# Graph network with edge attention and mean aggregation over 100000 edges

A Trainium2 kernel in raw Bass, and a series of changes to it. Each change is traced through the code, then its result is given.

The kernel runs in raw engine streams ordered by named semaphores in `S`; on the vector engine, `link` increments `S["v"]` and waits for it before the next instruction. Edges are scattered by destination and by source into record lists, while a bitonic sort over `[128, 2048]` fp32 keys, with tensor-engine transposes between its passes, groups edges by destination chunk and source chunk. Each key packs destination chunk, source chunk, destination position and source position into one integer, less `KEYOFF` so that its magnitude stays below 2^24. From the sorted keys the vector engine builds one-hots, the tensor engine multiplies them into 128 by 128 count matrices, and the sync queue stores these in `mt` and reloads them for three mean-aggregation rounds. Attention steps with 4 and 8 heads run as software pipelines over groups of eight tiles, with two- and four-slot rings guarded by semaphore counts.

## The inputs

The reference program's inputs, by name, type and shape:

~~~text
x: float32 [3125, 64]
src: int32 [100000]
dst: int32 [100000]
edge_attr_64: float32 [100000, 64]
L0_gnn_Wl: float32 [64, 64]
L0_gnn_Wr: float32 [64, 64]
L0_gnn_att: float32 [1, 4, 16]
L0_gnn_W1: float32 [64, 128]
L0_gnn_b1: float32 [64]
L0_gnn_W2: float32 [64, 64]
L0_gnn_b2: float32 [64]
L1_gnn_W1: float32 [192, 64]
L1_gnn_b1: float32 [64]
L1_gnn_W2: float32 [192, 64]
L1_gnn_b2: float32 [64]
L2_gnn_W: float32 [64, 128]
L2_gnn_b: float32 [64]
L3_gnn_W_att: float32 [64, 512]
L3_gnn_att_src: float32 [8, 64]
L3_gnn_att_dst: float32 [8, 64]
L3_gnn_bias_att: float32 [64]
L3_gnn_W1: float32 [64, 128]
L3_gnn_b1: float32 [128]
L3_gnn_W2: float32 [128, 64]
L3_gnn_b2: float32 [64]
L3_gnn_ln1_g: float32 [64]
L3_gnn_ln1_b: float32 [64]
L3_gnn_ln2_g: float32 [64]
L3_gnn_ln2_b: float32 [64]
~~~

## The kernel

This version passes the check below. Parts that the changes do not touch are left out, as marked.

~~~python
import concourse.bass as bass
from concourse import mybir
from contextlib import ExitStack
import numpy as np
N, D, E = 3125, 64, 100000
P = 128
NC = -(-N // P)
NF = N // P
NR = N - NF * P
NP = NC * P
EP = 125
EC = E // EP
GT = 8
NG = E // (GT * P) + NC
NT = NG * GT
assert NG % 4 == 2 and NG <= P
NG0 = 2 * NG
SG = EC // (2 * GT)
HT = GT // 2
SR = NG // 4
ST = EC // (4 * HT) - SR
MID = (NG - 10) // 4
assert MID >= ST + 2 and (SR + ST) * 4 * HT == EC
REC = D + 2
EPS, SLOPE = 1e-5, 0.2
PM, DENC = 256, 448
VA = 5
BIG = 1e30
H0, H3 = 4, 8
LG = 11
SW = 1 << LG
KEYOFF = 13 << 20
KEYINF = (NC << 20) + P
BT = 16
NB = 93
MT = NB * BT
CJ = NC + 3
NFIL = NC * CJ
KP = 80
assert E // P + NC * NC + 3 * NC <= MT
def build(nc, t, out):
    F, I, U, BF = mybir.dt.float32, mybir.dt.int32, mybir.dt.uint32, mybir.dt.bfloat16
    ALU, ACT, AX = mybir.AluOpType, mybir.ActivationFunctionType, mybir.AxisListType.X
    ctx = ExitStack()
    with ctx:
        def sb(name, shape, dt=F):
            return ctx.enter_context(nc.sbuf_tensor(name, shape, dt))
        def ps(name, shape):
            return ctx.enter_context(nc.psum_tensor(name, shape, F))
        def sem(name):
            return ctx.enter_context(nc.semaphore(name))
        rec = nc.dram_tensor("rec_dram", (P * NT, REC), F).ap()
        recv = rec.rearrange("(p t) f -> p t f", p=P)
        slist = nc.dram_tensor("slist_dram", (P * NT, 2), F).ap()
        slv = slist.rearrange("(p t) f -> p t f", p=P)
        tab = [nc.dram_tensor(f"tab{k}_dram", (NP, w), F).ap() for k, w in ((0, D), (1, D + H3))]
        mt = nc.dram_tensor("mt_dram", (NB, P, BT * P), BF).ap()
# ... lines 58 to 69 left out
        ctab = sb("ctab", [1, 2 * NG], I)
        jtab = sb("jtab", [1, MT], I)
        pidx_i = sb("pidx_i", [P, 8], I)
        kcol = sb("kcol", [P, 1])
        sgn = sb("sgn", [P, 8])
        pads = sb("pads", [NC, 128])
        arena = sb("arena", [P, 13312])
        arena2 = sb("arena2", [P, 6628])
        def cols(k, dt=F):
            v = arena[0:EP, k * EC:(k + 1) * EC]
            return v if dt == F else v.bitcast(dt)
        key_i = [cols(0, I), cols(1, I)]
        idf = [cols(2), cols(3)]
# ... lines 83 to 88 left out
        low_i = cols(15, I)
        iota_i = arena2[:, 2 * NG:2 * NG + P].bitcast(I)
        gmat = arena2[0:NC, 0:2 * NG].rearrange("p (l t) -> p l t", l=2)
        rowidx = [arena2[0:EP, 512 + l * EC:512 + (l + 1) * EC].bitcast(U) for l in range(2)]
        V3 = sb("V3", [P, GT, H3, D])
        V3f = V3[:].rearrange("p t h d -> p (t h d)")
        at = [H3 * D]
        def under_V3(parts, *shape):
            size = int(np.prod(shape))
            at[0] += size
            names = "abc"[:len(shape)]
            return V3f[0:parts, at[0] - size:at[0]].rearrange(f"p ({' '.join(names)}) -> p {' '.join(names)}", **dict(zip(names, shape)))
        slraw = under_V3(P, NT, 2)
        blank = under_V3(P, GT, REC)
# ... lines 103 to 106 left out
        tcol = sb("tcol", [NC, 2])
        t128 = sb("t128", [NC, 2, EP])
        endc = sb("endc", [NC, 2])
        sst = sb("sst", [EP, 4, HT, 2])
        rowst = sb("rowst", [EP, 4, GT], U)
        pdum = sb("pdum", [P, 2])
        vdum = sb("vdum", [1, 4])
        G = sb("G", [P, 4, GT, D + H3])
        oh = sb("oh", [P, 4, GT, P])
        ohb = sb("ohb", [P, 2, GT, P], BF)
        ohT = sb("ohT", [P, 2, GT, P], BF)
        pen = sb("pen", [P, 2, GT, P], BF)
        jst = sb("jst", [P, 4, GT], U)
        work = sb("work", [P, GT, D])
        mne = sb("mne", [P, GT * H3])
        sc = sb("sc", [P, 2, GT * H3])
        rem = sb("rem", [P, GT * H3])
        part = sb("part", [P, 2, GT, 3, H3], BF)
        sT = sb("sT", [3 * H3, 2, GT * P], BF)
        sel0 = sb("sel0", [3 * H0, H0, P], BF)
        sel3 = sb("sel3", [3 * H3, H3, P], BF)
        mx = sb("mx", [P, 2, H3])
        mn = sb("mn", [P, 2, H3])
        mnr = sb("mnr", [P, H3])
        mnp = sb("mnp", [P, 2, 3 * H3], BF)
        cr = sb("cr", [P, 2, H3])
        w = sb("w", [P, 2, GT * H3])
        V0 = sb("V0", [P, 2, GT, H0, D // H0 + 1])
        junk = sb("junk", [P, 2, GT * P], BF)
        ohf_ = oh[:].rearrange("p r t n -> p (r t n)")
        SB_ = [G[:].rearrange("p r t f -> p (r t f)")[:, 0:SW], ohf_[:, 0:SW]]
        bkoh = ohf_.bitcast(BF)[0:EP, :].rearrange("p (q f) -> p q f", q=2)[:, :, 0:2 * KP * NC].rearrange("p q (l c b) -> p q l c b", l=2, b=NC)
        KI = ohf_[:, 0:MT].bitcast(I)
        KI2 = ohf_[:, SW:SW + MT].bitcast(I)
        SL = G[:].rearrange("p r t f -> p (r t f)").bitcast(BF)[:, 0:MT]
        DL = G[:].rearrange("p r t f -> p (r t f)").bitcast(BF)[:, MT:2 * MT]
        mst = ohf_.bitcast(BF)[:, 2 * SW:4 * SW].rearrange("p (q f) -> p q f", q=2)
        Dg = junk[0:NC].rearrange("p q f -> p (q f)").bitcast(F)[:, 0:NFIL]
        kfm_i = arena2[:, 2200:2200 + NFIL].bitcast(I)
        itab = arena2[0:1, 2112:2112 + MT // 4].bitcast(I)
        kfm = arena2[:, 2200:2200 + NFIL]
        mring = ohf_.bitcast(BF).rearrange("p (r t n) -> p r t n", r=4, n=P)
        hsp = V3f.bitcast(BF)[:, 0:NC * 3 * D]
        hspv = hsp.rearrange("p (c k d) -> p c k d", k=3, d=D)
        X = sb("X", [P, NC, D])
        Hn = sb("Hn", [P, NC, D])
        M = sb("M", [P, NC * H3])
        AS = sb("AS", [P, NC, 2 * H3])
        Dn = arena2[:, 0:NC * H3]
        rden, rden0 = (arena2[:, k * NC * H3:(k + 1) * NC * H3].rearrange("p (c h) -> p c h", h=H3) for k in (2, 3))
        b1c0 = sb("b1c0", [D, 1]); b1c3 = sb("b1c3", [2 * D, 1])
        st = sb("st", [P, 4, NC])
        invdeg = sb("invdeg", [P, NC])
        hasin = sb("hasin", [P, NC])
        nbr_r = sb("nbr_r", [P, NC, D])
        deg = sb("deg", [P, NC])
        def area(k, n=1):
            return arena[:, k * NC * D:(k + n) * NC * D]
        GL = area(0).rearrange("p (c d) -> p c d", d=D)
        GR = area(3).rearrange("p (c d) -> p c d", d=D)
        NRT = area(1, 2)[0:D, :]
        CAT = area(4, 2).rearrange("p (c d) -> p c d", d=2 * D)
        T = area(6, 2)
        XC = arena2[:, 3328:3328 + NC * D].rearrange("p (c d) -> p c d", d=D)
        SQ = arena2[:, 3328 + NC * D:3328 + 2 * NC * D].rearrange("p (c d) -> p c d", d=D)
        A0 = arena2[:, 3328 + NC * D:3328 + NC * D + NC * H0 * (D // H0 + 1)]
        T2 = area(4, 2)
        own = {H0: area(4, 2).bitcast(BF)[:, 0:NC * 3 * D], H3: arena2[:, 4 * NC * H3:4 * NC * H3 + NC * 3 * H3 // 2].bitcast(BF)}
        TT = [ohT[:, q].rearrange("p t n -> p (t n)").bitcast(F) for q in range(2)]
        TB3 = arena[:, 0:NC * (D + H3)].rearrange("p (c d) -> p c d", d=D + H3)
        OUTN = XC
        acc3 = arena[:, 0:NC * H3 * D]
        wraw = sb("wraw", [D, 7 * D])
        WT = sb("WT", [P, 5, D])
        W1a = sb("W1a", [P, 2, D]); W1b = sb("W1b", [D, 2, D])
        Wp = sb("Wp", [P, 4, D])
        watt = V3[0:D, 0].rearrange("p h d -> p (h d)")
        attsd = ohT[0:D].rearrange("p q t d -> p (q t d)").bitcast(F).rearrange("p (s f) -> p s f", s=2)
        Asd = sb("Asd", [D, 2, H3])
        F1 = sb("F1", [D, 2 * D]); F2 = sb("F2", [2 * D, D])
        attb = sb("attb", [P, D])
        bias = sb("bias", [1, 5, D])
        lnb = sb("lnb", [P, 5, D])
        acc = ps("acc", [P, 4 * 512])
        accw = ps("accw", [P, 512])
        pu = ps("pu", [P, 512])
        pt = ps("pt", [P, 1024])
        ptb = pt[:, 0:512].bitcast(BF)
        psT = pt[:, 512:1024].bitcast(BF)
        names = """iota sel rcp jdone const keys v cnt tot tcol end gm ct ctab rows blank fill attr0 attr1 recst pd scat0 scat1 sst
            sscat0 sscat1 sscat2 sscat3 rob rld0 rld1 rld2 rld3 roh rmm vl slist x wts wtp wtc lnv lns tsrc tp tc lin ev tb up upc xp
            aoh aohf atr aoht apen aown au asp ast asc abc amx amn amp acr apm ad aw av aag aA
            doh dohf dtr doht dpen down du dsp dst dsc dbc dmx dmn dmp dcr dpm dd dw dv dva dag dA
            dden ddn coh cmm init3
            fac ftp ftc fmm out
            bk bkm pdg pbc srt stp moh mmm mev mo0 mo1 ml0 ml1 ml2 ml3 pix""".split()
        names += [f"{x}{k}{r}" for x in "ad" for k in "jg" for r in range(4)]
        S = {x: sem("s_" + x) for x in names}
        attr_v = t["edge_attr_64"].rearrange("(p j) d -> p j d", p=EP)
        block = ctx.enter_context(nc.Block())
        def ring_slot(a, r):
            slot = (a.r + r * NB) % 4
            return slot, (len(range(slot, r * NB, 4)) + a.turn + 1) * 16
        def pairs(eng, n, body):
            for q in range(2):
                body(0, q, True)
            with eng.Fori(1, n) as i:
                for q in range(2):
                    body(i, q, False)
        class Group:
            def __init__(self, i, t):
                self.g, self.r, self.q, self.turn = i * 4 + t, t % 4, t % 2, i + t // 4
        def after(eng, which, val):
            if not (isinstance(val, int) and val <= 0):
                eng.wait_ge(which, val)
        def quads(eng, n, body, begin=0, end=None):
            if begin == 0:
                for t in range(4):
                    body(Group(0, t))
            turns = n // 4 if end is None else end
            if turns > max(begin, 1):
                with eng.Fori(max(begin, 1), turns) as i:
                    for t in range(4):
                        body(Group(i, t))
            if end is None:
                for t in range(n % 4):
                    body(Group(n // 4, t))
        def pipe(eng, n, step, part=1, between=None, extra=None):
            def at(i, t, all_in=False):
                step(*[Group(i, t + d) if all_in or 0 <= 4 * i + t + d < n else None for d in (2, 1, 0, -1)])
            turns = (n - 2) // 4
            for t in range(-2, 4):
                at(0, t)
                if extra and t >= 0:
                    extra(0, t)
            if part > 1:
                with eng.Fori(1, part) as i:
                    for t in range(4):
                        at(i, t, True)
                        if extra:
                            extra(i, t)
            if between:
                between()
            with eng.Fori(part, turns) as i:
                for t in range(4):
                    at(i, t, True)
            for t in range(4 * turns, n + 1):
                at(0, t)
        @block.sync
        def _(sp):
            sp.dma_start(key_i[0], t["dst"].rearrange("(p j) -> p j", p=EP)).then_inc(S["keys"], 16)
            sp.dma_start(key_i[1], t["src"].rearrange("(p j) -> p j", p=EP)).then_inc(S["keys"], 16)
            sp.wait_ge(S["x"], 1)
            sp.dma_start(X[:, 0:NF, :], t["x"][0:NF * P, :].rearrange("(c p) d -> p c d", p=P)).then_inc(S["wts"], 16)
            sp.dma_start(X[0:NR, NF, :], t["x"][NF * P:N, :]).then_inc(S["wts"], 16)
# ... lines 262 to 287 left out
            def matrices_out(a):
                sp.wait_ge(S["mev"], 2 * a.g + 2)
                sp.dma_start(mt[bass.ds(a.g, 1)].rearrange("o p f -> p (o f)"), mst[:, a.q, :]).then_inc(S[f"mo{a.q}"], 16)
            quads(sp, NB, matrices_out)
            for q in range(2):
                sp.wait_ge(S[f"scat{q}"], SG * 16 * GT)
            def recs(a):
                after(sp, S["rmm"], a.g - 3)
                sp.dma_start(G[:, a.r, :, 0:REC], recv[:, bass.ds(a.g * GT, GT), :]).then_inc(S[f"rld{a.r}"], 16)
            quads(sp, NG, recs)
            def table(k, n, src):
                sp.wait_ge(S["tsrc"], n)
                sp.dma_start(tab[k].rearrange("(c p) d -> p c d", p=P), src).then_inc(S["tb"], 16)
            def stage_gathers(x, n, R0, mid=None):
                def body(a):
                    after(sp, S[f"{x}g{a.r}"], (R0[a.r] + a.turn) * 16 * GT)
                    sp.dma_start(jst[:, a.r, :], jidx[:, bass.ds(a.g * GT, GT)]).then_inc(S[f"{x}j{a.r}"], 16)
                if mid is None:
                    quads(sp, n, body)
                    return
                quads(sp, n, body, 0, mid)
                for r in range(4):
# ... lines 310 to 318 left out
            for r in range(3):
                def matrices_in(a):
                    slot, _ = ring_slot(a, r)
                    after(sp, S["cmm"], r * NB + a.g - 3)
                    sp.dma_start(mring[:, slot].rearrange("p t n -> p (t n)"), mt[bass.ds(a.g, 1)].rearrange("o p f -> p (o f)")
                                 ).then_inc(S[f"ml{slot}"], 16)
                quads(sp, NB, matrices_in)
            table(1, 5, TB3)
            stage_gathers("d", NG, (0,) * 4)
# ... lines 328 to 332 left out
        def _(gp):
            gp.iota(iota_i[:], [[1, P]], base=0, channel_multiplier=0).then_inc(S["iota"], 1)
            gp.iota(pidx_i[:, 7:8], [[0, 1]], base=0, channel_multiplier=1).then_inc(S["pix"], 1)
            gp.iota(kfm_i, [[32, NC], [1, CJ]], base=0, channel_multiplier=0).then_inc(S["pix"], 1)
            gp.memset(ones[:], 1.0).then_inc(S["const"], 1)
            gp.memset(zrow[:], 0.0).then_inc(S["const"], 1)
# ... lines 339 to 359 left out
            def hold(sem_, val, count):
                gp.wait_ge(S["pd"], count)
                gp.wait_ge(sem_, val)
                nc.gpsimd.tensor_tensor(pdum[:, 1:2], pdum[:, 0:1], pdum[:, 0:1], ALU.add).then_inc(S["pd"], 1)
            def scatter_recs(i, q, first):
                hold(S[f"attr{q}"], (i + 1) * 16, i * 4 + 2 * q + 1)
                hold(S["recst"], (2 * i + q + 1) * 3, i * 4 + 2 * q + 2)
                for k in range(GT):
                    gp.indirect_dma_start(rec[:, :], bass.IndirectOffsetOnAxis(ap=rowst[:, q, k:k + 1], axis=0),
                                          recst[:, q, k, :], None).then_inc(S[f"scat{q}"], 16)
            pairs(gp, SG, scatter_recs)
            def scatter_s(g, r, count):
                hold(S["sst"], (g + 1) * 3, count)
                for k in range(HT):
                    gp.indirect_dma_start(slist[:, :], bass.IndirectOffsetOnAxis(ap=rowst[:, r, k:k + 1], axis=0),
                                          sst[:, r, k, :], None).then_inc(S[f"sscat{r}"], 16)
# ... lines 376 to 389 left out
                def rows_and_scatter(a):
                    rows(a, held[0], 3)
                    scatter_s(a.g + 4 * SR, a.r, held[0] + a.g * 3 + 2)
# ... lines 393 to 400 left out
        def _(act):
            A = nc.scalar
# ... lines 403 to 407 left out
            def transposed(K, dst=None):
                for b in range(-(-NC // 4)):
                    m = min(4, NC - 4 * b) * P
                    act.wait_ge(S["tp"], ntc[0] + 1)
                    bank = (ntc[0] % 2) * 512
                    A.copy((T if dst is None else dst)[0:K, b * 512:b * 512 + m], pt[0:K, bank:bank + m]).then_inc(S["tc"], 1)
                    ntc[0] += 1
            def sqrt_():
                nln[0] += 1
                act.wait_ge(S["lnv"], nln[0])
                A.activation(st[:, 2, :], st[:, 1, :], ACT.Sqrt).then_inc(S["lns"], 1)
            def ff_up(n0, func, K, b1):
                for g in range(8):
                    act.wait_ge(S["up"], n0 + g + 1)
                    A.activation(T2[0:K, g * 400:(g + 1) * 400], (pu, accw)[g % 2][0:K, 0:400], func, bias=b1[:]).then_inc(S["upc"], 1)
# ... lines 423 to 425 left out
            def stage(i, q, first):
                c = bass.ds((i * 2 + q) * GT, GT)
                if not first:
                    act.wait_ge(S[f"scat{q}"], i * 16 * GT)
                nc.scalar.dma_start(recst[:, q, :, 0:D], attr_v[:, c, :]).then_inc(S[f"attr{q}"], 16)
                nc.scalar.copy(recst[:, q, :, D:D + 1], idf[1][:, c].unsqueeze(2)).then_inc(S["recst"], 1)
                nc.scalar.copy(recst[:, q, :, D + 1:D + 2], lof[0][:, c].unsqueeze(2)).then_inc(S["recst"], 1)
                nc.scalar.copy(rowst[:, q, :], rowidx[0][:, c]).then_inc(S["recst"], 1)
# ... lines 434 to 436 left out
            def stage_s(s, r, turn):
                c = bass.ds(s * HT, HT)
                after(act, S[f"sscat{r}"], turn * 16 * HT)
                nc.scalar.copy(sst[:, r, :, 0:1], idf[0][:, c].unsqueeze(2)).then_inc(S["sst"], 1)
                nc.scalar.copy(sst[:, r, :, 1:2], lof[1][:, c].unsqueeze(2)).then_inc(S["sst"], 1)
                nc.scalar.copy(rowst[:, r, 0:HT], rowidx[1][:, c]).then_inc(S["sst"], 1)
            def rec_oh(a):
                act.wait_ge(S["roh"], a.g + 1)
                after(act, S["rmm"], a.g - 1)
                nc.scalar.copy(ohb[:, a.q], oh[:, a.r]).then_inc(S["rob"], 1)
            def rec_oh_and_stage(a):
                rec_oh(a)
                stage_s(a.g, a.r, a.turn)
# ... lines 450 to 454 left out
                def rescale(b):
                    act.wait_ge(S[x + "mn"], 3 * b.g + 2)
                    after(act, S[x + "A"], 2 * (b.g - 1))
                    A.activation(cr[:, b.q, 0:H], cr[:, b.q, 0:H], ACT.Exp).then_inc(S[x + "cr"], 1)
                def step(z, a, b, c):
                    def weighted(k):
                        for h in range(H):
                            last = A.activation(V3[:, k, h, :], G[:, c.r, k, 0:D], ACT.Copy,
                                                scale=w[:, c.q, k * H + h:k * H + h + 1])
                        last.then_inc(S[x + "va"], 1)
# ... lines 465 to 521 left out
        def _(v):
            V = nc.vector
            n = [0]
            def link(ins):
                n[0] += 1
                ins.then_inc(S["v"], 1)
                v.wait_ge(S["v"], n[0])
# ... lines 529 to 550 left out
            v.wait_ge(S["tot"], 1)
            link(V.tensor_scalar(tcol[:], pu[0:NC, 0:2], float(GT * P - 1), None, ALU.add))
            link(V.tensor_copy(tcol_i[:], tcol[:]))
            link(V.tensor_scalar(tcol_i[:], tcol_i[:], (GT * P).bit_length() - 1, None, ALU.logical_shift_right))
            link(V.tensor_copy(tcol[:], tcol_i[:]))
            for l in range(2):
                last = V.tensor_scalar(t128[:, l, :], ones[0:NC, 0:EP], tcol[:, l:l + 1], float(GT * P), ALU.mult, ALU.mult)
                last.then_inc(S["tcol"], 1)
            v.wait_ge(S["end"], 1)
# ... lines 560 to 564 left out
            v.wait_ge(S["ct"], 1)
            V.tensor_scalar(ctab[:, :], acc[0:1, 0:2 * NG], float(NC - 1), None, ALU.min).then_inc(S["ctab"], 1)
            with v.Fori(0, NC) as b:
                bs = iota[0:EP, bass.ds(b, 1)]
# ... lines 569 to 578 left out
            for l in range(2):
                link(V.tensor_scalar(key_i[0], slot[l], -1.0, None, ALU.add))
                link(V.tensor_scalar(key_i[1], key_i[0], 7, None, ALU.logical_shift_right))
                link(V.tensor_scalar(key_i[0], key_i[0], 127, None, ALU.bitwise_and))
                link(V.tensor_copy(pos[0], key_i[0]))
                link(V.tensor_copy(pos[1], key_i[1]))
                link(V.scalar_tensor_tensor(slot[l], pos[0], float(NT), pos[1], ALU.mult, ALU.add))
                V.tensor_copy(rowidx[l][:], slot[l]).then_inc(S["rows"], 1)
            def bucket_ones(i, q, first):
                c = bass.ds((i * 2 + q) * KP, KP)
                if not first:
                    v.wait_ge(S["bkm"], i * 2 + q - 1)
                for l in range(2):
                    V.tensor_tensor(bkoh[:, q, l], iota[0:EP, 0:NC].unsqueeze(1).to_broadcast([EP, KP, NC]),
                                    bkf[l][:, c].unsqueeze(2).to_broadcast([EP, KP, NC]), ALU.is_equal).then_inc(S["bk"], 1)
            pairs(v, EC // (2 * KP), bucket_ones)
            link(V.memset(SB_[0], float(KEYINF - KEYOFF)))
            keys = SB_[0][0:EP, 0:EC]
            link(V.scalar_tensor_tensor(keys, bkf[0], 32.0, bkf[1], ALU.mult, ALU.add))
            link(V.scalar_tensor_tensor(keys, keys, 128.0, lof[0], ALU.mult, ALU.add))
            link(V.tensor_scalar(keys, keys, 256.0, float(-KEYOFF), ALU.mult, ALU.add))
            link(V.tensor_tensor(keys, keys, lof[1], ALU.add))
            v.wait_ge(S["pix"], 2)
            link(V.tensor_copy(kcol[:], pidx_i[:, 7:8]))
            for q in range(7):
                link(V.tensor_scalar(pidx_i[:, q:q + 1], pidx_i[:, 7:8], q, 1, ALU.logical_shift_right, ALU.bitwise_and))
            link(V.tensor_copy(sgn[:, 0:7], pidx_i[:, 0:7]))
            link(V.tensor_scalar(sgn[:, 0:7], sgn[:, 0:7], -2.0, 1.0, ALU.mult, ALU.add))
            link(V.tensor_scalar(kfm, kfm_i, float(1 << 15), float(-(NC << 20)), ALU.mult, ALU.add))
            v.wait_ge(S["bkm"], EC // KP)
            count = pu[0:NC, 160:160 + NC]
            tiles, ti, need = pads[:, 0:NC], pads[:, 32:32 + NC], pads[:, 64:64 + CJ]
            row, row_i = pads[:, 96:100], pads[:, 100:104].bitcast(I)
            link(V.tensor_scalar(ti, count, float(P - 1), None, ALU.add))
            link(V.tensor_copy(tiles.bitcast(I), ti))
            link(V.tensor_scalar(tiles.bitcast(I), tiles.bitcast(I), 7, None, ALU.logical_shift_right))
            link(V.tensor_copy(ti, tiles.bitcast(I)))
            link(V.scalar_tensor_tensor(need[:, 0:NC], ti, float(P), count, ALU.mult, ALU.subtract))
            link(V.tensor_reduce(row[:, 0:1], ti, AX, ALU.add))
            link(V.tensor_scalar(row[:, 1:2], row[:, 0:1], 3.0, None, ALU.add))
            link(V.tensor_copy(row_i[:, 0:1], row[:, 1:2]))
            link(V.tensor_scalar(row_i[:, 0:1], row_i[:, 0:1], 2, None, ALU.logical_shift_right))
            link(V.tensor_copy(row[:, 1:2], row_i[:, 0:1]))
            link(V.scalar_tensor_tensor(row[:, 2:3], row[:, 1:2], 4.0, row[:, 0:1], ALU.mult, ALU.subtract))
            for m in range(3):
                link(V.tensor_scalar(need[:, NC + m:NC + m + 1], row[:, 2:3], float(m), float(P), ALU.is_gt, ALU.mult))
            V.tensor_tensor(Dg.rearrange("p (i j) -> p i j", j=CJ), ident[0:NC, 0:NC].unsqueeze(2).to_broadcast([NC, NC, CJ]),
                            need.unsqueeze(1).to_broadcast([NC, NC, CJ]), ALU.mult).then_inc(S["pdg"], 1)
            nln = [0]
            def norm(dst, src, g=None, b=None):
# ... lines 629 to 640 left out
                else:
                    link(V.tensor_tensor(XC, XC, lnb[:, g, :].unsqueeze(1).to_broadcast([P, NC, D]), ALU.mult))
                    link(V.tensor_tensor(dst, XC, lnb[:, b, :].unsqueeze(1).to_broadcast([P, NC, D]), ALU.add))
            acc_n = acc[:, 0:NC * D].rearrange("p (c d) -> p c d", d=D)
            v.wait_ge(S["wts"], 16 * 31)
            for k in range(2):
# ... lines 647 to 649 left out
            def parts_of(rows, H, width):
                p = [own[H].rearrange("p (c k d) -> p c k d", k=3, d=width)[:, :, k, :] for k in range(3)]
                left = SQ[:, :, 0:width]
                link(V.tensor_copy(p[0], rows))
                link(V.tensor_tensor(left, rows, p[0], ALU.subtract))
                link(V.tensor_copy(p[1], left))
                link(V.tensor_tensor(p[2], left, p[1], ALU.subtract))
# ... lines 657 to 664 left out
            V.tensor_copy(GR, acc_n).then_inc(S["tsrc"], 1)
            v.wait_ge(S["pbc"], 1)
            for h in range(2):
                fill = SB_[0][:, EC + h * NFIL // 2:EC + (h + 1) * NFIL // 2]
                link(V.scalar_tensor_tensor(fill, pt[:, h * 512:h * 512 + NFIL // 2], kcol[:, 0:1], kfm[:, h * NFIL // 2:(h + 1) * NFIL // 2],
                                            ALU.is_gt, ALU.mult))
                link(V.tensor_scalar(fill, fill, float(KEYINF - KEYOFF), None, ALU.add))
            at, turned = [0], [0]
            def compare(dist, size):
                src, dst = SB_[at[0]], SB_[1 - at[0]]
                def halves(buf, lo, step):
                    if size is None:
                        return buf.rearrange("p (g k d) -> p g k d", k=2, d=dist)[:, :, lo, :]
                    both = buf.rearrange("p (o r g k d) -> p o r g k d", r=2, g=size // (2 * dist), k=2, d=dist)
                    return [both[:, :, r, :, lo if r == 0 or not step else 1 - lo, :] for r in range(2)]
                if size is None:
                    V.tensor_tensor(halves(dst, 0, 0), halves(src, 0, 0), halves(src, 1, 0), ALU.min).then_inc(S["v"], 1)
                    V.tensor_tensor(halves(dst, 1, 0), halves(src, 0, 0), halves(src, 1, 0), ALU.max).then_inc(S["v"], 1)
                    n[0] += 2
                else:
                    for op, k in ((ALU.min, 0), (ALU.max, 1)):
                        o, a, b = halves(dst, k, 1), halves(src, 0, 0), halves(src, 1, 0)
                        for r in range(2):
                            V.tensor_tensor(o[r], a[r], b[r], op).then_inc(S["v"], 1)
                            n[0] += 1
                at[0] = 1 - at[0]
                v.wait_ge(S["v"], n[0])
            def signed(k):
                buf = SB_[at[0]]
                link(V.tensor_scalar(buf, buf, sgn[:, k - LG:k - LG + 1], None, ALU.mult))
            def turn_over(k=None):
                V.memset(vdum[:, 0:1], 0.0).then_inc(S["srt"], 1)
                dst = SB_[1 - at[0]]
                for q in range(4):
                    v.wait_ge(S["stp"], 4 * turned[0] + q + 1)
                    o, i = dst[:, q * 512:(q + 1) * 512], acc[:, q * 512:(q + 1) * 512]
                    if k is None:
                        V.tensor_copy(o, i).then_inc(S["v"], 1)
                    else:
                        V.tensor_scalar(o, i, sgn[:, k - LG:k - LG + 1], None, ALU.mult).then_inc(S["v"], 1)
                    n[0] += 1
                v.wait_ge(S["v"], n[0])
                turned[0] += 1
                at[0] = 1 - at[0]
            for k in range(1, LG + 8):
                if k == LG:
                    signed(k)
                if k > LG:
                    turn_over()
                    for q in reversed(range(k - LG)):
                        compare(1 << q, 1 << (k - LG) if k < LG + 7 else None)
                    turn_over(k if k < LG + 7 else None)
                for q in reversed(range(min(k, LG))):
                    compare(1 << q, 1 << k if k < LG else None)
                if LG <= k < LG + 7:
                    signed(k)
            V.memset(vdum[:, 0:1], 0.0).then_inc(S["srt"], 1)
            v.wait_ge(S["stp"], 4 * turned[0] + 4)
            link(V.tensor_copy(KI.rearrange("p (g b) -> p b g", b=BT), acc[:, :].rearrange("p (b g) -> p b g", g=P)[:, :, 0:NB]))
            link(V.tensor_scalar(KI2, KI, 255, None, ALU.bitwise_and))
            link(V.tensor_copy(SL, KI2))
            link(V.tensor_scalar(KI2, KI, 8, 127, ALU.logical_shift_right, ALU.bitwise_and))
            link(V.tensor_copy(DL, KI2))
            link(V.tensor_scalar(jtab[:], KI[0:1, :], 15, 31, ALU.logical_shift_right, ALU.bitwise_and))
            link(V.tensor_scalar(jtab[:], jtab[:], NC - 1, None, ALU.min))
            link(V.tensor_scalar(itab, KI[0:1, :].rearrange("o (g k) -> o g k", k=4)[:, :, 0], float(KEYOFF), None, ALU.add))
            link(V.tensor_scalar(itab, itab, 20, None, ALU.logical_shift_right))
            link(V.tensor_scalar(itab, itab, NC - 1, None, ALU.min))
            def matrix_ones(u, q):
                after(v, S["mmm"], u - 1)
                for o, lo in ((ohT, SL), (ohb, DL)):
                    V.tensor_tensor(o[:, q], iotab[:].unsqueeze(1).to_broadcast([P, GT, P]),
                                    lo[:, bass.ds(u * GT, GT)].unsqueeze(2).to_broadcast([P, GT, P]), ALU.is_equal).then_inc(S["moh"], 1)
            def matrix_kept(u, q, slot, uses):
                v.wait_ge(S["mmm"], u + 1)
                after(v, S[f"mo{slot}"], uses * 16)
                V.tensor_copy(mst[:, slot, q * GT * P:(q + 1) * GT * P], acc[:, q * GT * P:(q + 1) * GT * P]).then_inc(S["mev"], 1)
            def matrices(a):
                matrix_ones(a.g * 2, 0)
                if not (isinstance(a.g, int) and a.g == 0):
                    matrix_kept(a.g * 2 - 1, 1, 1 - a.q, (a.turn - a.r // 4) * 2 + a.r // 2 - 1 if a.q else a.turn * 2 + a.r // 2 - 1)
                matrix_ones(a.g * 2 + 1, 1)
                matrix_kept(a.g * 2, 0, a.q, a.turn * 2 + a.r // 2)
            quads(v, NB, matrices)
            matrix_kept(2 * NB - 1, 1, (NB - 1) % 2, (NB - 1) // 2)
            for q in range(2):
                v.wait_ge(S[f"mo{q}"], 16 * len(range(q, NB, 2)))
            def rec_tiles(a):
                v.wait_ge(S[f"rld{a.r}"], (a.turn + 1) * 16)
                c = bass.ds(a.g * GT, GT)
                V.tensor_copy(jidx[:, c].unsqueeze(2), G[:, a.r, :, D:D + 1]).then_inc(S["rcp"], 1)
                V.tensor_copy(iloc[:, c].unsqueeze(2), G[:, a.r, :, D + 1:REC]).then_inc(S["rcp"], 1)
                after(v, S["rmm"], a.g - 3)
                V.tensor_tensor(oh[:, a.r], iota1.unsqueeze(1).to_broadcast([P, GT, P]),
                                G[:, a.r, :, D + 1:REC].to_broadcast([P, GT, P]), ALU.is_equal).then_inc(S["roh"], 1)
            quads(v, NG, rec_tiles)
            v.wait_ge(S["rmm"], NG)
            link(V.tensor_copy(nbr_r[:], acc_n))
            link(V.tensor_copy(deg[:], accw[:, 0:NC]))
            link(V.tensor_scalar(invdeg[:], deg[:], 1.0, None, ALU.max))
            link(V.reciprocal(invdeg[:], invdeg[:]))
            link(V.tensor_scalar(hasin[:], deg[:], 0.0, None, ALU.is_gt))
            deg_b = invdeg[:].unsqueeze(2).to_broadcast([P, NC, D])
            V.tensor_tensor(nbr_r[:], nbr_r[:], deg_b, ALU.mult).then_inc(S["ev"], 1)
            V.memset(vdum[:, 0:1], 0.0).then_inc(S["jdone"], 1)
            def second_list():
                v.wait_ge(S["slist"], 16)
                link(V.tensor_copy(iloc[:, NT:2 * NT], slraw[:, :, 1]))
                link(V.tensor_copy(jidx[:, NT:2 * NT], slraw[:, :, 0]))
                V.memset(vdum[:, 3:4], 0.0).then_inc(S["jdone"], 1)
            def chunk_of(g):
                return nc.values_load(ctab[0:1, bass.ds(g, 1)], engines=[mybir.EngineType.DVE], min_val=0, max_val=NC - 1,
                                      skip_runtime_bounds_check_because="the table is capped at the last chunk")
            def onehots(o, which, a):
                V.tensor_tensor(o, iotab[:].unsqueeze(1).to_broadcast([P, GT, P]),
                                iloc[:, bass.ds(a.g * GT, GT)].unsqueeze(2).to_broadcast([P, GT, P]),
                                ALU.is_equal).then_inc(which, 1)
            def attention(x, n, H):
                HD = D // H0 + 1 if H == H0 else D
# ... lines 784 to 804 left out
                def step(z, a, b, c):
                    def maxima(heads):
                        for h in heads:
                            v.wait_ge(S[x + "bc"], H * b.g + h + 1)
                            after(v, S[x + "mx"], H * b.g + h - 1)
                            V.memset(vdum[:, 1 + h % 2:2 + h % 2], 0.0)
                            V.tensor_tensor_reduce(out=junk[:, h % 2], in0=pen[:, b.q].rearrange("p t n -> p (t n)"),
                                                   in1=acc[:, (h % 2) * 1024:(h % 2) * 1024 + 1024], scale=1.0, scalar=-BIG,
                                                   op0=ALU.add, op1=ALU.max, accum_out=mx[:, b.q, h:h + 1]).then_inc(S[x + "mx"], 1)
                    def add_up():
# ... lines 815 to 824 left out
                    def add_weights():
                        dn = Dn[:, bass.ds(chunk_of(c.g) * H, H)]
                        v.wait_ge(S["dden"], c.g + 1)
                        v.wait_ge(S[x + "cr"], c.g + 1)
                        after(v, S["ddn"], 2 * c.g)
                        V.tensor_tensor(dn, dn, cr[:, c.q, 0:H], ALU.mult).then_inc(S["ddn"], 1)
                        v.wait_ge(S["ddn"], 2 * c.g + 1)
                        V.tensor_tensor(dn, dn, pu[:, DENC:DENC + H], ALU.add).then_inc(S["ddn"], 1)
# ... lines 833 to 934 left out
            def split_rows():
                link(V.tensor_copy(hspv[:, :, 0, :], Hn[:]))
                link(V.tensor_tensor(SQ, Hn[:], hspv[:, :, 0, :], ALU.subtract))
                link(V.tensor_copy(hspv[:, :, 1, :], SQ))
                V.tensor_tensor(hspv[:, :, 2, :], SQ, hspv[:, :, 1, :], ALU.subtract).then_inc(S["tsrc"], 1)
            norm(Hn[:], X[:])
            split_rows()
            for r in range(3):
                v.wait_ge(S["cmm"], (r + 1) * NB)
                link(V.tensor_copy(CAT[:, :, 0:D], Hn[:]))
                link(V.tensor_tensor(CAT[:, :, D:2 * D], acc_n, deg_b, ALU.mult))
# ... lines 946 to 994 left out
        def _(pe):
# ... lines 996 to 1010 left out
            def bucket_count(i, q, first):
                pe.wait_ge(S["bk"], 4 * i + 2 * q + 2)
                for k in range(KP):
                    last = nc.tensor.matmul(pu[0:NC, 160:160 + NC], bkoh[:, q, 0, k, :], bkoh[:, q, 1, k, :],
                                            start=first and q == 0 and k == 0, stop=True, skip_group_check=True)
                last.then_inc(S["bkm"], 1)
            pairs(pe, EC // (2 * KP), bucket_count)
            pe.wait_ge(S["wts"], 16 * 31)
# ... lines 1019 to 1025 left out
            def transposes(src, K):
                for b in range(-(-NC // 4)):
                    if ntp[0] >= 2:
                        pe.wait_ge(S["tc"], ntp[0] - 1)
                    bank = (ntp[0] % 2) * 512
                    for j in range(min(4, NC - 4 * b)):
                        last = nc.tensor.transpose(pt[0:K, bank + j * P:bank + (j + 1) * P], src[:, 4 * b + j, :], ident[:])
                    last.then_inc(S["tp"], 1)
                    ntp[0] += 1
            def product(parts, width, bk=None):
                pe.wait_ge(S["tc"], ntp[0])
                for c in range(NC):
# ... lines 1038 to 1043 left out
            def hidden(W, K, n0):
                pe.wait_ge(S["tc"], ntp[0])
                for g in range(8):
                    if g >= 2:
                        pe.wait_ge(S["upc"], n0 + g - 1)
                    nc.tensor.matmul((pu, accw)[g % 2][0:W.shape[1], 0:400], W, T[0:K, g * 400:(g + 1) * 400],
                                     start=True, stop=True).then_inc(S["up"], 1)
                pe.wait_ge(S["upc"], n0 + 8)
            def zero_acc():
                for k in range(4):
                    nc.tensor.matmul(acc[:, k * 512:(k + 1) * 512], zrow[0:1, 0:P], zrow[0:1, :], start=True, stop=True,
                                     skip_group_check=True)
                zero_accw()
            def zero_accw():
                nc.tensor.matmul(accw[:, :], zrow[0:1, 0:P], zrow[0:1, :], start=True, stop=True, skip_group_check=True)
# ... lines 1059 to 1065 left out
            def chunk_of(g):
                return nc.values_load(ctab[0:1, bass.ds(g, 1)], engines=[mybir.EngineType.PE], min_val=0, max_val=NC - 1,
                                      skip_runtime_bounds_check_because="the table is capped at the last chunk")
            pe.wait_ge(S["pdg"], 1)
            for h in range(2):
                last = nc.tensor.matmul(pt[:, h * 512:h * 512 + NFIL // 2], ones[0:NC, :], Dg[:, h * NFIL // 2:(h + 1) * NFIL // 2],
                                        start=True, stop=True)
            last.then_inc(S["pbc"], 1)
            at = 0
            for k in range(15):
                pe.wait_ge(S["srt"], k + 1)
                if k % 2 == 0:
                    at = (at + (LG * (LG + 1) // 2 if k == 0 else 1 + LG)) % 2
                else:
                    at = (at + 1 + (k + 1) // 2) % 2
                for b in range(16):
                    last = nc.tensor.transpose(acc[:, b * P:(b + 1) * P], SB_[at][:, b * P:(b + 1) * P], ident[:])
                    if b % 4 == 3:
                        last.then_inc(S["stp"], 1)
            def matrix_mm(a):
                for q in range(2):
                    u = a.g * 2 + q
                    pe.wait_ge(S["moh"], u * 2 + 2)
                    after(pe, S["mev"], u - 1)
                    for k in range(GT):
                        last = nc.tensor.matmul(acc[:, (q * GT + k) * P:(q * GT + k + 1) * P], ohT[:, q, k, :], ohb[:, q, k, :],
                                                start=True, stop=True)
                    last.then_inc(S["mmm"], 1)
            quads(pe, NB, matrix_mm)
            pe.wait_ge(S["mev"], 2 * NB)
            zero_acc()
            def rec_mm(a):
# ... lines 1098 to 1106 left out
            def attention(x, n, H, width):
                sel = sel0 if H == H0 else sel3
                HD = D // H0 + 1 if H == H0 else D
                pmb = accw if H == H0 else pu
                def step(z, a, b, c):
                    def spread(h):
                        after(pe, S[x + "mx"], H * b.g + h - 1)
                        for j in range(2):
                            last = nc.tensor.matmul(acc[:, (h % 2) * 1024 + j * 512:(h % 2) * 1024 + j * 512 + 512], sel[:, h, :],
                                                    sT[0:3 * H, b.q, j * 512:(j + 1) * 512], start=True, stop=True)
                        last.then_inc(S[x + "bc"], 1)
# ... lines 1118 to 1126 left out
                    def parts_transposed():
                        pe.wait_ge(S[x + "sp"], 4 * (a.g + 1))
                        after(pe, S[x + "sc"], a.g)
                        pa = part[:, a.q].rearrange("p t k h -> p (t k h)")
                        for k in range(GT):
                            last = nc.tensor.transpose(psT[0:3 * H, k * P:(k + 1) * P], pa[:, k * 3 * H:(k + 1) * 3 * H], identb[:])
                        last.then_inc(S[x + "st"], 1)
# ... lines 1134 to 1254 left out
_INS = ['x', 'src', 'dst', 'edge_attr_64', 'L0_gnn_Wl', 'L0_gnn_Wr', 'L0_gnn_att', 'L0_gnn_W1', 'L0_gnn_b1', 'L0_gnn_W2', 'L0_gnn_b2',
# ... lines 1256 to 1258 left out
def kernel(**inputs):
# ... lines 1260 to 1265 left out
    for name in _INS:
        a = _np.ascontiguousarray(inputs[name])
        arrays[f"in_{name}_dram"] = a
        args[name] = nc.dram_tensor(f"in_{name}_dram", a.shape, _mybir.dt.from_np(a.dtype), kind="ExternalInput").ap()
    out = nc.dram_tensor("out_0_dram", (N, D), _mybir.dt.float32, kind="ExternalOutput").ap()
# ... lines 1271 to 1274 left out
~~~

## The check

Each version is built for the chip and then run in the instruction-level simulator with its race detector on. The run must end, and the outputs must be finite and agree with the reference within bounds. A version can fail by a data race (a PSUM bank conflict among them), a semaphore race, a deadlock, NaN or inf, wrong values, a read of memory that it has not written, or a refusal by the build. The simulator fills memory that was never written with NaN and refuses most reads of bytes that still belong to an earlier tile.

## Change 1, to the kernel above

~~~diff
--- before.py
+++ after.py
@@ -143,7 +143,7 @@
         mst = ohf_.bitcast(BF)[:, 2 * SW:4 * SW].rearrange("p (q f) -> p q f", q=2)
         Dg = junk[0:NC].rearrange("p q f -> p (q f)").bitcast(F)[:, 0:NFIL]
         kfm_i = arena2[:, 2200:2200 + NFIL].bitcast(I)
-        itab = arena2[0:1, 2112:2112 + MT // 4].bitcast(I)
+        itab = arena[0:1, 12800:12800 + MT // 4].bitcast(I)
         kfm = arena2[:, 2200:2200 + NFIL]
         mring = ohf_.bitcast(BF).rearrange("p (r t n) -> p r t n", r=4, n=P)
         hsp = V3f.bitcast(BF)[:, 0:NC * 3 * D]
~~~

The change moves `itab` from columns 2112 onward of `arena2` to columns 12800 onward of `arena`, with the same length, partition and integer view. Two things are to be checked: whether columns 12800 to 13171 of `arena` are written by nothing else between the writes of `itab` and its last read, and whether every reader of `itab` is ordered after its final write.

`cols(k)` hands out blocks of `EC` = 800 columns of `arena`, and `low_i = cols(15, I)` covers 12000 to 12799; a block 16 would need columns up to 13600, past the 13312 that exist. `area(k, n)` hands out blocks of `NC * D` = 1600: `T = area(6, 2)`, which `transposed` fills, covers 9600 to 12799, and `CAT` and `T2` cover 6400 to 9599. `acc3` ends at `NC * H3 * D` = 12800 and `TB3` at 1800. `MT // 4` is 372, so `itab` takes 12800 to 13171, inside the tensor and clear of every one of these views.

Each of the three writes of `itab` sits in a `link`, so the third has completed before `matrix_ones` issues its first compare. The tensor engine starts `matrix_mm` behind `moh` at 2 and leaves that stage behind `mev` at 2 * 93 = 186. The sync queue stores matrices to `mt` only behind `mev`, which `matrix_kept` raises after those links. The move changes no wait, and work on the stored matrices, where group chunks matter, follows the final value.

Verdict: it passes the check.

Result: the version passed the check.

## Change 2, to the kernel above

~~~diff
--- before.py
+++ after.py
@@ -720,7 +720,8 @@
                     signed(k)
             V.memset(vdum[:, 0:1], 0.0).then_inc(S["srt"], 1)
             v.wait_ge(S["stp"], 4 * turned[0] + 4)
-            link(V.tensor_copy(KI.rearrange("p (g b) -> p b g", b=BT), acc[:, :].rearrange("p (b g) -> p b g", g=P)[:, :, 0:NB]))
+            link(V.tensor_scalar(KI.rearrange("p (g b) -> p b g", b=BT), acc[:, :].rearrange("p (b g) -> p b g", g=P)[:, :, 0:NB],
+                                 float(KEYOFF), None, ALU.add))
             link(V.tensor_scalar(KI2, KI, 255, None, ALU.bitwise_and))
             link(V.tensor_copy(SL, KI2))
             link(V.tensor_scalar(KI2, KI, 8, 127, ALU.logical_shift_right, ALU.bitwise_and))
~~~

The change replaces the copy of the sorted keys from `acc` into `KI` by an add of `KEYOFF`, and leaves the lines that compute `itab` as they were. Two things are to be checked: whether `itab` holds each group's chunk number after its own add of `KEYOFF` and shift by 20, and whether `KI` holds every key exactly, down to the low bits that `SL` takes.

The key lines build `bkf[0]` * 2^20 + `bkf[1]` * 2^15 + `lof[0]` * 256 + `lof[1]`, less `KEYOFF` = 13 * 2^20. With the new add, `KI` carries the chunk number c in bits 20 and up. The untouched `itab` line adds `float(KEYOFF)` once more, so the shift by 20 gives c + 13. The `min` with `NC - 1` = 24 leaves 13 to 23 for chunks 0 to 10, and 24 for chunks 11 to 24. Every group of chunks 0 to 23 gets a foreign number: nothing is left for chunks 0 to 12, and chunk 24 collects the groups of fourteen chunks.

`KI` has a second fault. The Trainium skill's page "VectorE: DVE Perf Modes" states fp32 arithmetic, exact only below 2^24. From chunk 16 the restored key is at least 16 * 2^20 = 2^24, where the spacing is 2, so an odd low bit is lost before `SL` is taken. This rounding comes seven instructions before the add of `itab`, but it shifts or drops only odd source positions in nine chunks; the false `itab` misplaces whole groups, and the aggregated values are wrong.

Verdict: it gives wrong values.

Result: the version gave wrong values.

~~~text
output 0 (3125, 64): relative error 3.651e-01 (under 2e-2 is asked for); farthest at (3097, 60): 17.288131713867188 for -1.0959804058074951
~~~

## Change 3, to the kernel above

~~~diff
--- before.py
+++ after.py
@@ -720,15 +720,15 @@
                     signed(k)
             V.memset(vdum[:, 0:1], 0.0).then_inc(S["srt"], 1)
             v.wait_ge(S["stp"], 4 * turned[0] + 4)
-            link(V.tensor_copy(KI.rearrange("p (g b) -> p b g", b=BT), acc[:, :].rearrange("p (b g) -> p b g", g=P)[:, :, 0:NB]))
+            link(V.tensor_scalar(KI.rearrange("p (g b) -> p b g", b=BT), acc[:, :].rearrange("p (b g) -> p b g", g=P)[:, :, 0:NB],
+                                 float(KEYOFF), None, ALU.add))
             link(V.tensor_scalar(KI2, KI, 255, None, ALU.bitwise_and))
             link(V.tensor_copy(SL, KI2))
             link(V.tensor_scalar(KI2, KI, 8, 127, ALU.logical_shift_right, ALU.bitwise_and))
             link(V.tensor_copy(DL, KI2))
             link(V.tensor_scalar(jtab[:], KI[0:1, :], 15, 31, ALU.logical_shift_right, ALU.bitwise_and))
             link(V.tensor_scalar(jtab[:], jtab[:], NC - 1, None, ALU.min))
-            link(V.tensor_scalar(itab, KI[0:1, :].rearrange("o (g k) -> o g k", k=4)[:, :, 0], float(KEYOFF), None, ALU.add))
-            link(V.tensor_scalar(itab, itab, 20, None, ALU.logical_shift_right))
+            link(V.tensor_scalar(itab, KI[0:1, :].rearrange("o (g k) -> o g k", k=4)[:, :, 0], 20, None, ALU.logical_shift_right))
             link(V.tensor_scalar(itab, itab, NC - 1, None, ALU.min))
             def matrix_ones(u, q):
                 after(v, S["mmm"], u - 1)
~~~

The change adds `KEYOFF` to the sorted keys as they go from `acc` into `KI`, and computes `itab` by shifting `KI` directly, without an add of its own. Two things are to be checked: whether `itab` receives each group's chunk number from the shift of the strided `KI` view, and whether `KI` holds every key exactly after the add, including the bits that `SL` and `DL` take.

`KI` now holds c * 2^20 plus a remainder of at most 24 * 2^15 + 127 * 256 + 127 = 819071 for an edge and 27 * 2^15 + 128 = 884864 for a fill key of chunk c, below 2^20 = 1048576 by far more than any rounding here. The shift by 20 of every fourth element thus yields c, and the filler `KEYINF`, 25 * 2^20 + 128, yields 25 and is capped at 24. The 372 entries of `itab` are right without their own add.

The add into `KI` runs in fp32, which the Trainium skill's page "VectorE: DVE Perf Modes" calls exact only below 2^24. The keys in `acc` satisfy that because they carry -`KEYOFF`; after the add, chunks 16 to 24 start at 16 * 2^20 = 2^24, where the spacing is 2. An odd key there is a tie and goes to the even mantissa: 16777217 becomes 16777216, and 16777219 becomes 16777220. A source position with remainder 1 modulo 4 drops by one, and one with remainder 3 rises by one, 127 becoming 128.

The carry stops in the 8-bit field, so `DL` and `jtab` stay right. `SL` does not: `ohT` marks a neighbouring source or none, and means for nodes from 2048 on are wrong.

Verdict: it gives wrong values.

Result: the version gave wrong values.

~~~text
output 0 (3125, 64): relative error 4.061e-02 (under 2e-2 is asked for); farthest at (2491, 24): 1.1381092071533203 for -0.08718007802963257
~~~
